# A change to a kernel

A Trainium2 kernel in Tile for eight cores. Each change is traced through the code before it is run; then its result is given, and at the end why.

## The inputs

From the reference program:

~~~python
kernel_name = 'mk_recurrent_d1_jaxref_r8_fec977'
~~~

The reference program's inputs, by name, type and shape, before any split over the cores:

~~~text
L0_attn_x: bfloat16 [1, 2048, 128]
L0_attn_Wq: bfloat16 [128, 128]
L0_attn_Wk: bfloat16 [128, 128]
L0_attn_Wv: bfloat16 [128, 128]
L0_attn_Wo: bfloat16 [128, 128]
L0_attn_gamma: bfloat16 [128]
L0_attn_beta: bfloat16 [128]
L0_ffn_ln1_w: bfloat16 [128]
L0_ffn_ln2_w: bfloat16 [128]
L0_ffn_Wq: bfloat16 [128, 128]
L0_ffn_bq: bfloat16 [128]
L0_ffn_Wk: bfloat16 [128, 32]
L0_ffn_bk: bfloat16 [32]
L0_ffn_Wv: bfloat16 [128, 32]
L0_ffn_bv: bfloat16 [32]
L0_ffn_qn_w: bfloat16 [8]
L0_ffn_kn_w: bfloat16 [8]
L0_ffn_Wg: bfloat16 [8, 8]
L0_ffn_bg: bfloat16 [8]
L0_ffn_Wo: bfloat16 [128, 128]
L0_ffn_bo: bfloat16 [128]
L0_ffn_Wr: bfloat16 [128, 8]
L0_ffn_br: bfloat16 [8]
L0_ffn_W1: bfloat16 [8, 128, 512]
L0_ffn_b1: bfloat16 [8, 512]
L0_ffn_W2: bfloat16 [8, 256, 128]
L0_ffn_b2: bfloat16 [8, 128]
~~~

## The kernel

This version passes the check below. Parts that the changes do not touch are left out, as marked.

~~~python
import numpy as np
import ml_dtypes
import concourse.bass as bass
from concourse import mybir
from contextlib import ExitStack
F32 = mybir.dt.float32
BF16 = mybir.dt.bfloat16
I32 = mybir.dt.int32
U32 = mybir.dt.uint32
ALU = mybir.AluOpType
ACTF = mybir.ActivationFunctionType
AX = mybir.AxisListType
ET = mybir.EngineType
SC = float(1.0 / np.sqrt(8.0))
BIG = 3.0e38
VORD = [0, 1, 15, 2, 14, 3, 13, 4, 12, 5, 11, 6, 10, 7, 9, 8]
VPOS = {kt: i for i, kt in enumerate(VORD)}
NA = 4
def input_shard_spec():
    return {}
def _tables():
    p = np.arange(128)
    r = p % 32
    cm = np.zeros((128, 8), np.float32)
    cm[:, 0] = r // 8 == 0
    cm[:, 1] = r // 8 == 1
    cm[:, 2] = (r == 16) | (r == 17)
    iota8 = np.broadcast_to(np.arange(8, dtype=np.float32), (128, 8))
    hm16 = (p[:, None] // 8 == np.arange(16)[None, :]).astype(np.float32)
    ident = np.eye(128, dtype=np.float32)
    cf = np.concatenate([cm, iota8, hm16, ident], 1).astype(np.float32)
    inv = 1.0 / 10000.0 ** (np.arange(0, 8, 2, dtype=np.float32) / 8)
    t = np.arange(2048, dtype=np.float32)
    fr = np.outer(t, inv.astype(np.float32)).astype(np.float32)
    cos, sin = np.cos(fr).astype(np.float32), np.sin(fr).astype(np.float32)
    cos8 = np.concatenate([cos, cos], 1)
    sin8 = np.concatenate([-sin, sin], 1)
    rep = (p[None, :] % 8 == np.arange(8)[:, None]).astype(np.float32)
    pc = np.zeros((8, 128, 80), np.float32)
    for c in range(8):
        for e in range(2):
            tt = 8 * (128 * e + p) + c
            pc[c, :, 8 * e : 8 * e + 8] = cos8[tt]
            pc[c, :, 16 + 8 * e : 24 + 8 * e] = sin8[tt]
            tt = 256 * c + 128 * e + p
            pc[c, :, 48 + 8 * e : 56 + 8 * e] = cos8[tt]
            pc[c, :, 64 + 8 * e : 72 + 8 * e] = sin8[tt]
        pc[c, :, 32:48] = p[:, None] <= 8 * np.arange(16)[None, :] + c
    return cf, ident, rep, pc
# ... lines 50 to 52 left out
    ch = []
# ... lines 54 to 65 left out
def _paired(nk, t0, q0, U):
    W = 16 * nk
# ... lines 68 to 75 left out
def seg_chunks(kind):
    if kind == "A":
        return _pack(_paired(16, 0, 0, 2))
    if kind == "F0":
        return _pack(_paired(8, 0, 0, 4))
    units = [[dict(u=(0, k), g=g, U=4, w=128, pieces=[(k, 128, 128, 0, False)]) for g in range(4)] for k in range(8)]
    return _pack(units + _paired(8, 8, 128, 4))
def kernel(tc, ins, outs):
# ... lines 84 to 91 left out
    I = lambda n: ins["L0_" + n]
    x2 = I("attn_x")[:, :, :].rearrange("o t d -> (o t) d")
    V, S, G, PE = nc.vector, nc.scalar, nc.gpsimd, nc.tensor
    with ExitStack() as st:
        cp = st.enter_context(tc.sbuf_pool(name="cp", bufs=1))
        wp = st.enter_context(tc.sbuf_pool(name="wp", bufs=2))
        pp = st.enter_context(tc.sbuf_pool(name="pp", bufs=7))
        sp = st.enter_context(tc.psum_pool(name="sp", bufs=2))
        mp = st.enter_context(tc.psum_pool(name="mp", bufs=1))
        ap_ = st.enter_context(tc.psum_pool(name="accp", bufs=1))
        st.enter_context(tc.manual_schedule(engines={ET.PE}))
        S.preload_act_table_set("natural_log_exp_and_others")
        T = lambda shape, dt, name: cp.tile(shape, dt, name=name)
        pid = nc.sync.partition_id()
        xk = T([128, 2, 128], BF16, "xk")
        xc = x2.rearrange("(c e p) d -> c p e d", c=8, p=128)
        nc.sync.dma_start(out=xk[:], in_=xc[bass.ds(pid, 1)].rearrange("o p e d -> (o p) e d"))
        xl = T([128, 2, 128], BF16, "xl")
        x8 = x2.rearrange("(e p c) d -> c p e d", c=8, p=128)
        nc.sync.dma_start(out=xl[:], in_=x8[bass.ds(pid, 1)].rearrange("o p e d -> (o p) e d"))
        pc = T([128, 80], F32, "pc")
        nc.sync.dma_start(out=pc[:], in_=pc_d[bass.ds(pid, 1)].rearrange("o p f -> (o p) f"))
        def ld(q, shape, dt, name, src):
            t = T(shape, dt, name)
            q.dma_start(out=t[:], in_=src)
            return t
        idb = ld(S, [128, 128], BF16, "idb", id_d[:, :])
        wk_ = ld(S, [128, 128], BF16, "wk_", I("attn_Wk")[:, :])
        wq_ = ld(S, [128, 128], BF16, "wq_", I("attn_Wq")[:, :])
        cf = ld(S, [128, cf_np.shape[1]], F32, "cf", cf_d[:, :])
        wf = T([128, 192], BF16, "wf")
        nc.sync.dma_start(out=wf[:, 0:128], in_=I("ffn_Wq")[:, :])
        nc.sync.dma_start(out=wf[:, 128:160], in_=I("ffn_Wk")[:, :])
        nc.sync.dma_start(out=wf[:, 160:192], in_=I("ffn_Wv")[:, :])
        wv_ = ld(nc.sync, [128, 128], BF16, "wv_", I("attn_Wv")[:, :])
        ln1 = ld(G, [128, 1], BF16, "ln1", I("ffn_ln1_w")[:].unsqueeze(1))
        bqkv = T([128, 192], BF16, "bqkv")
        G.dma_start(out=bqkv[:, 0:128], in_=I("ffn_bq")[:].partition_broadcast(128))
        G.dma_start(out=bqkv[:, 128:160], in_=I("ffn_bk")[:].partition_broadcast(128))
        G.dma_start(out=bqkv[:, 160:192], in_=I("ffn_bv")[:].partition_broadcast(128))
        qn = ld(nc.sync, [128, 8], BF16, "qn", I("ffn_qn_w")[:].partition_broadcast(128))
        kn = ld(nc.sync, [128, 8], BF16, "kn", I("ffn_kn_w")[:].partition_broadcast(128))
        bone, bm0, bm1 = cf[:, 2:3], cf[:, 0:1], cf[:, 1:2]
# ... lines 135 to 138 left out
        V.memset(eps[:, 2:3], 1e-11)
        eps5, eps6, eps11 = eps[:, 0:1], eps[:, 1:2], eps[:, 2:3]
        wkT = T([128, 2, 4, 32], BF16, "wkT")
        wqT = T([128, 2, 4, 32], BF16, "wqT")
        V.memset(wkT[:], 0.0)
        V.memset(wqT[:], 0.0)
        qtok = T([128, 2, 4, 4, 32], BF16, "qtok")
        ktok = T([128, 2, 4, 32], BF16, "ktok")
        V.memset(qtok[:], 0.0)
# ... lines 148 to 151 left out
        VA = T([128, 16, 16, 9], BF16, "VA")
        VF = T([128, 16, 4, 9], BF16, "VF")
        V.memset(VA[:, :, :, 8:9], 1.0)
        onesm = T([128, 128], BF16, "onesm")
# ... lines 156 to 158 left out
        def layernorm(x, nm):
            mv = T([128, 2, 2], F32, "mv" + nm)
            rs = T([128, 2], F32, "rs" + nm)
            o = T([128, 2, 128], BF16, "xn" + nm)
            st6 = wp.tile([128, 2, 6], F32, name="st6", tag="st6")
            for e in range(2):
                V.bn_stats(st6[:, e, :], x[:, e, :])
                V.bn_aggr(mv[:, e, :], st6[:, e, :])
            l5 = wp.tile([128, 2], F32, name="l5", tag="l5")
            l6 = wp.tile([128, 2], F32, name="l6", tag="l6")
            r1 = T([128, 2], F32, "r1" + nm)
            S.activation(l5[:], mv[:, :, 1], ACTF.Ln, bias=eps5)
            S.activation(rs[:], l5[:], ACTF.Exp, scale=-0.5)
            S.activation(l6[:], mv[:, :, 1], ACTF.Ln, bias=eps11, scale=1.0 + 1e-6)
            for e in range(2):
                V.tensor_scalar(o[:, e, :], x[:, e, :], mv[:, e, 0:1], rs[:, e : e + 1], ALU.subtract, ALU.mult)
            V.tensor_tensor(l5[:], l5[:], l6[:], ALU.subtract)
            S.activation(r1[:], l5[:], ACTF.Exp, scale=0.5)
            return mv, rs, o, r1
        mvk, rsk, xnk, r1k = layernorm(xk, "k")
        ps0 = sp.tile([128, 3, 512], F32, name="ps0", tag="s")
        ps1 = sp.tile([128, 3, 512], F32, name="ps1", tag="s")
        wps = ps0[:, 0, :].bitcast(BF16)
        PE.transpose(wps[:, 0:128], wk_[:], idb[:])
        PE.transpose(wps[:, 128:256], wq_[:], idb[:])
        S.copy(wkT[:, :, :, 0:16], wps[:, 0:128].rearrange("c (g p x) -> c p g x", g=4, p=2))
        S.copy(wqT[:, :, :, 0:16], wps[:, 128:256].rearrange("c (g p x) -> c p g x", g=4, p=2))
        xnTk = T([128, 256], BF16, "xnTk")
        xnTq = T([128, 256], BF16, "xnTq")
        K0L = T([128, 256], BF16, "K0L")
        K1L = T([128, 260], BF16, "K1L")
        QA = T([128, 2, 2, 256], BF16, "QA")
        psK, psQ = ps0[:, 1, :], ps0[:, 2, :]
        flat = lambda t, p: t[:, p].rearrange("c g x -> c (g x)")
        pt = ps1[:, 0, 0:256].bitcast(BF16)
        for e in range(2):
            PE.transpose(pt[:, 128 * e : 128 * e + 128], xnk[:, e, :], idb[:])
        V.tensor_copy(xnTk[:], pt[:, 0:256])
        PE.matmul(psK[:, 0:256], flat(wkT, 0), xnTk[:], start=True, stop=True)
        V.tensor_scalar(K0L[:], psK[:, 0:256], bone, None, ALU.add)
        mvl, rsl, xnq, r1q = layernorm(xl, "q")
        wfs = T([128, 192], BF16, "wfs")
        V.tensor_scalar(wfs[:], wf[:], ln1[:], None, ALU.mult)
        psf = ps1[:, 1, 0:384].rearrange("p (e f) -> p e f", e=2)
        for e in range(2):
            PE.matmul(psf[:, e, 128:192], xnTk[:, 128 * e : 128 * e + 128], wfs[:, 128:192], start=True, stop=True)
        for e in range(2):
            PE.transpose(pt[:, 256 + 128 * e : 384 + 128 * e], xnq[:, e, :], idb[:])
        S.copy(xnTq[:], pt[:, 256:512])
        PE.matmul(psQ[:, 0:256], flat(wqT, 0), xnTq[:], start=True, stop=True)
        S.activation(QA[:, 0, 0, :], psQ[:, 0:256], ACTF.Copy, scale=bm0)
        S.activation(QA[:, 0, 1, :], psQ[:, 0:256], ACTF.Copy, scale=bm1)
        xnG = T([128, 8, 256], BF16, "xnG")
        K0G = T([128, 8, 256], BF16, "K0G")
        K1G = T([128, 8, 260], BF16, "K1G")
        kfG = T([128, 8, 256], BF16, "kfG")
        ALLG = [list(range(8))]
        with tc.collective(replica_groups=ALLG, shared_outs=[xnG[:], K0G[:]], sems=2) as cc:
            cc.remote_dma_broadcast_einops(K0G[:], K0L[:], remote_sem=cc.sems[0], repeat="R p f -> S p R f")
            cc.remote_dma_broadcast_einops(xnG[:], xnTk[:], remote_sem=cc.sems[1], repeat="R p f -> S p R f")
            cc.wait_inc(cc.sems[0], 16, acquire=[K0G[:]])
            cc.wait_inc(cc.sems[1], 16, acquire=[xnG[:]])
        for e in range(2):
            PE.matmul(psf[:, e, 0:128], xnTq[:, 128 * e : 128 * e + 128], wfs[:, 0:128], start=True, stop=True)
        psKQ = ap_.tile([128, 512], F32, name="psKQ", tag="acc")
        PE.matmul(psKQ[:, 0:256], flat(wkT, 1), xnTk[:], start=True, stop=True)
        PE.matmul(psKQ[:, 256:512], flat(wqT, 1), xnTq[:], start=True, stop=True)
        pwv = ps1[:, 2, 0:64].bitcast(BF16)
        wvT = T([128, 128], BF16, "wvT")
        PE.transpose(pwv, wv_[:], idb[:])
        S.copy(wvT[:].rearrange("p (h d) -> p h d", d=8), pwv.rearrange("p (d h) -> p h d", h=16))
        qkv = T([128, 2, 192], F32, "qkv")
        for r1, cols in ((r1k, slice(128, 192)), (r1q, slice(0, 128))):
            for e in range(2):
                V.scalar_tensor_tensor(
                    qkv[:, e, cols], psf[:, e, cols], r1[:, e : e + 1], bqkv[:, cols], ALU.mult, ALU.add
                )
        G.memset(K1L[:, 256:260], 0.0)
        def rope(eng, lo, hi, co):
            H = (hi - lo) // 8
            n = 2 * H * 8
            t1 = wp.tile([128, 256], F32, name=f"rt1{lo}", tag=f"rt1{lo}")
            t2 = wp.tile([128, 256], F32, name=f"rt2{lo}", tag=f"rt2{lo}")
            ms = wp.tile([128, 32], F32, name=f"ms{lo}", tag=f"ms{lo}")
            sv = qkv[:, :, lo:hi].rearrange("p e (h d) -> p e h d", d=8)
            v4 = lambda t: t[:, 0:n].rearrange("p (e h d) -> p e h d", e=2, d=8)
            cb = pc[:, co : co + 16].rearrange("p (e d) -> p e d", e=2).unsqueeze(2).to_broadcast([128, 2, H, 8])
            sb = pc[:, co + 16 : co + 32].rearrange("p (e d) -> p e d", e=2).unsqueeze(2).to_broadcast([128, 2, H, 8])
            eng.tensor_tensor(v4(t1), sv, cb, ALU.mult)
            eng.tensor_tensor(v4(t2)[:, :, :, 0:4], sv[:, :, :, 4:8], sb[:, :, :, 0:4], ALU.mult)
            eng.tensor_tensor(v4(t2)[:, :, :, 4:8], sv[:, :, :, 0:4], sb[:, :, :, 4:8], ALU.mult)
            eng.tensor_tensor(t1[:, 0:n], t1[:, 0:n], t2[:, 0:n], ALU.add)
            eng.tensor_tensor(t2[:, 0:n], t1[:, 0:n], t1[:, 0:n], ALU.mult)
            V.tensor_reduce(ms[:, 0 : 2 * H], t2[:, 0:n].rearrange("p (a d) -> p a d", d=8), AX.X, ALU.add)
            S.activation(ms[:, 0 : 2 * H], ms[:, 0 : 2 * H], ACTF.Ln, bias=eps6, scale=0.125)
            S.activation(ms[:, 0 : 2 * H], ms[:, 0 : 2 * H], ACTF.Exp, scale=-0.5)
            return v4(t1), ms[:, 0 : 2 * H].rearrange("p (e h) -> p e h", e=2)
        k1, kms = rope(V, 128, 160, 48)
        V.tensor_copy(ktok[:, :, :, 8:16], qkv[:, :, 160:192].rearrange("p e (g d) -> p e g d", d=8))
        V.tensor_tensor(ktok[:, :, :, 0:8], k1, kms.unsqueeze(3).to_broadcast([128, 2, 4, 8]), ALU.mult)
        kfl = T([128, 256], BF16, "kfl")
        mask = T([128, 16], BF16, "mask")
        G.tensor_copy(mask[:], pc[:, 32:48])
        q1, qms = rope(V, 0, 128, 0)
        V.tensor_scalar(K1L[:, 0:256], psKQ[:, 0:256], bone, None, ALU.add)
        V.tensor_scalar(QA[:, 1, 0, :], psKQ[:, 256:512], bm0, None, ALU.mult)
        V.tensor_scalar(QA[:, 1, 1, :], psKQ[:, 256:512], bm1, None, ALU.mult)
        qkw = T([128, 8], F32, "qkw")
        G.tensor_tensor(qkw[:], qn[:], kn[:], ALU.mult)
        q1f = q1.rearrange("p e h d -> p (e h) d")
        V.tensor_tensor(q1f, q1f, qkw[:].unsqueeze(1).to_broadcast([128, 32, 8]), ALU.mult)
        for e in range(2):
            V.tensor_tensor(
                qtok[:, e, :, :, 0:8].rearrange("p j g d -> p g j d"),
                q1[:, e].rearrange("p (g j) d -> p g j d", g=4),
                qms[:, e].rearrange("p (g j) -> p g j", g=4).unsqueeze(3).to_broadcast([128, 4, 4, 8]),
                ALU.mult,
            )
        QF = T([128, 4, 256], BF16, "QF")
        def f_k():
            ps = mp.tile([128, 256], BF16, name="pkf", tag="m")
            for e in range(2):
                PE.transpose(ps[:, 128 * e : 128 * e + 128], ktok[:, e].rearrange("p g x -> p (g x)"), idb[:])
            V.tensor_copy(kfl[:], ps[:])
            with tc.collective(replica_groups=ALLG, shared_outs=[kfG[:], K1G[:]], sems=2) as cc:
                cc.remote_dma_broadcast_einops(kfG[:], kfl[:], remote_sem=cc.sems[0], repeat="R p f -> S p R f")
                cc.remote_dma_broadcast_einops(K1G[:], K1L[:], remote_sem=cc.sems[1], repeat="R p f -> S p R f")
                cc.wait_inc(cc.sems[0], 16, acquire=[kfG[:]])
                cc.wait_inc(cc.sems[1], 16, acquire=[K1G[:]])
        def f_q():
            ps = mp.tile([128, 4, 256], BF16, name="pqf", tag="m")
            for j in range(4):
                for e in range(2):
                    PE.transpose(ps[:, j, 128 * e : 128 * e + 128], qtok[:, e, j].rearrange("p g x -> p (g x)"), idb[:])
            V.tensor_copy(QF[:], ps[:])
        def f_v(half):
            ps = mp.tile([128, 8, 128], BF16, name="pvf", tag="m")
            for i in range(8):
                kt = 8 * half + i
                PE.transpose(ps[:, i, :], kfG[:, kt // 2, 128 * (kt % 2) : 128 * (kt % 2) + 128], idb[:])
            V.tensor_copy(
                VF[:, 8 * half : 8 * half + 8], ps[:].rearrange("p k (g x) -> p k g x", g=4)[:, :, :, 8:17]
            )
        def a_v(b):
            ps = mp.tile([128, 4, 128], F32, name="pva", tag="m")
            for i in range(4):
                kt = VORD[4 * b + i]
                PE.matmul(ps[:, i, :], xnG[:, kt // 2, 128 * (kt % 2) : 128 * (kt % 2) + 128], wvT[:], start=True, stop=True)
            V.tensor_copy(VA[:, 4 * b : 4 * b + 4, :, 0:8], ps[:].rearrange("p k (h d) -> p k h d", d=8))
# ... lines 308 to 319 left out
        b2 = ld(nc.sync, [8, 128], BF16, "b2", I("ffn_b2")[:, :])
# ... lines 321 to 323 left out
        w2 = T([128, 2, 8, 128], BF16, "w2")
        def big_loads():
            G.tensor_copy(w1[0:1, 0, 0:1], kfG[0:1, 7, 0:1])
            G.tensor_copy(w2[0:1, 0, 0, 0:1], kfG[0:1, 7, 0:1])
            nc.sync.dma_start(out=w1[:], in_=I("ffn_W1")[:, :, :].rearrange("e d f -> d e f"))
            for c in range(2):
                nc.sync.dma_start(
                    out=w2[:, c], in_=I("ffn_W2")[:, 128 * c : 128 * c + 128, :].rearrange("e p d -> p e d")
                )
        woC = T([128, 128], BF16, "woC")
        bW = T([128, 128], F32, "bW")
# ... lines 335 to 338 left out
        def prep_a():
            ps = mp.tile([128, 128], BF16, name="pwo", tag="m")
            PE.transpose(ps[:], wo_[:], idb[:])
            woS = T([128, 128], BF16, "woS")
            woT = T([128, 128], BF16, "woT")
            V.tensor_scalar(woS[:], ps[:], gam[:], None, ALU.mult)
            V.tensor_copy(woT[:], ps[:])
            betb = T([128, 128], BF16, "betb")
            G.tensor_copy(betb[:], bet[:].to_broadcast([128, 128]))
            def more():
                ps2 = mp.tile([128, 2, 128], F32, name="pwc", tag="m")
                PE.matmul(ps2[:, 0, :], onesm[:], woS[:], start=True, stop=True)
                PE.matmul(ps2[:, 1, :], betb[:], woT[:], start=True, stop=True)
                V.tensor_tensor(woC[:], woS[:], ps2[:, 0, :], ALU.subtract)
                V.tensor_copy(bW[:], ps2[:, 1, :])
            return more
        def prep_f():
            pg = mp.tile([128, 9], F32, name="pg", tag="m")
# ... lines 357 to 368 left out
        OA = T([128, 2, 128], BF16, "OA")
        OF = T([128, 2, 128], F32, "OF")
# ... lines 371 to 373 left out
        items = [(si, ch) for si, (_, _, chs) in enumerate(segs) for ch in chs]
        NI = len(items)
        seg0 = [sum(len(c) for _, _, c in segs[:i]) for i in range(len(segs) + 1)]
        Pt, pst = {}, {}
        def poff(ch, b):
            return sum(x["U"] * x["w"] for x in ch[:b])
        def scores(idx):
            si, ch = items[idx]
            br_, p, _ = segs[si]
            if br_ == "A":
                kG, Q = (K0G if p == 0 else K1G), QA[:, p]
            else:
                kG, Q = kfG, QF[:]
            pst[idx] = ps = sp.tile([128, 3, 512], F32, name="ps", tag="s")
            todo = []
            for b, bk in enumerate(ch):
                rows = slice(32 * bk["g"], 32 * bk["g"] + 32)
                U, w = bk["U"], bk["w"]
                pv = ps[:, b, 0 : U * w].rearrange("p (u c) -> p u c", u=U)
                for i, (kt, q0, n, off, _) in enumerate(bk["pieces"]):
                    todo.append((i, pv[:, :, off : off + n], rows, kt, q0, n))
            for _, o, rows, kt, q0, n in sorted(todo, key=lambda x: x[0]):
                PE.matmul(
                    o, kG[rows, kt // 2, 128 * (kt % 2) : 128 * (kt % 2) + 128], Q[rows, :, q0 : q0 + n],
                    start=True, stop=True,
                )
        def expo(idx):
            si, ch = items[idx]
            ps = pst.pop(idx)
            Pt[idx] = P = pp.tile([128, 1536], BF16, name="P", tag="P")
            tot = poff(ch, len(ch))
            if all(bk["U"] * bk["w"] == 256 for bk in ch):
                iv, ov = ps[:, 0 : len(ch), 0:256], P[:, 0:tot].rearrange("p (b c) -> p b c", c=256)
            else:
                iv, ov = ps[:].rearrange("p b c -> p (b c)")[:, 0:tot], P[:, 0:tot]
            S.activation(ov, iv, ACTF.Exp, scale=SC)
            b0 = 0
            while b0 < len(ch):
                b1_ = b0
                while b1_ < len(ch) and ch[b1_]["u"] == ch[b0]["u"]:
                    b1_ += 1
                bk = ch[b0]
                nu = (b1_ - b0) * bk["U"]
                v = P[:, poff(ch, b0) : poff(ch, b1_)].rearrange("p (u c) -> p u c", c=bk["w"])
                for _, _, _, off, diag in bk["pieces"]:
                    if diag:
                        vv = v[:, :, off : off + 16]
                        V.scalar_tensor_tensor(
                            vv, vv, BIG, mask[:].unsqueeze(1).to_broadcast([128, nu, 16]), ALU.min, ALU.mult
                        )
                b0 = b1_
# ... lines 425 to 433 left out
        def av(ui):
            _, si, blocks = units[ui]
            br_, p, _ = segs[si]
            if si not in acc_of:
                acc_of[si] = ap_.tile([128, 512], F32, name="acc", tag="acc")
# ... lines 439 to 464 left out
        def finish(si):
# ... lines 466 to 471 left out
            ot = wp.tile([128, 512], dt_, name="ot" + br_, tag="ot" + br_)
# ... lines 473 to 479 left out
            def trans():
                po = mp.tile([128, 4, 4, 32], dt_, name="po", tag="m")
# ... lines 482 to 485 left out
                rc = wp.tile([128, 4, 4], F32, name="rc", tag="rc")
# ... lines 487 to 500 left out
        g_sb = T([128, 2, 128], F32, "g_sb")
        xb = T([128, 2, 128], F32, "xb")
        def post(e):
            L = {}
            W = lambda shape, dt, name: wp.tile(shape, dt, name=name, tag=name)
            def gate_t():
                ps = mp.tile([128, 128], F32, name="pT", tag="m")
                PE.transpose(ps[:], OF[:, e, :], idf)
                L["oTb"] = oTb = W([128, 128], BF16, "oTb")
                L["oT"] = oT = W([128, 128], F32, "oT")
                V.tensor_copy(oTb[:], ps[:])
                V.tensor_copy(oT[:], ps[:])
            def gate():
                ps = mp.tile([128, 128], F32, name="pgt", tag="m")
                PE.matmul(ps[:], bd[:].rearrange("p h d -> p (h d)"), L["oTb"][:], start=True, stop=True)
                eg = W([128, 128], F32, "eg")
                S.activation(eg[:], ps[:], ACTF.Exp, bias=nbg[:], scale=-1.0)
                V.tensor_scalar(eg[:], eg[:], 1.0, None, ALU.add)
                go = W([128, 128], F32, "go")
                V.reciprocal(eg[:], eg[:])
                V.tensor_tensor(go[:], L["oT"][:], eg[:], ALU.mult)
                L["gh"] = gh = W([128, 128], BF16, "gh")
                L["gl"] = gl = W([128, 128], BF16, "gl")
                V.tensor_copy(gh[:], go[:])
                V.tensor_tensor(gl[:], go[:], gh[:], ALU.subtract)
            def wo():
                ps = mp.tile([128, 128], F32, name="pw", tag="m")
# ... lines 528 to 539 left out
            def xr_t():
                ps = mp.tile([128, 128], F32, name="pxr", tag="m")
                PE.transpose(ps[:], L["xr"][:], idf)
                L["xrT"] = xrT = W([128, 128], F32, "xrT")
                V.tensor_copy(xrT[:], ps[:])
            def router():
                ps = mp.tile([128, 8], F32, name="plg", tag="m")
# ... lines 547 to 565 left out
            def oh_t():
                ps = mp.tile([8, 128], BF16, name="poh", tag="m")
                PE.transpose(ps[:], L["oh"][:], idb[:])
                L["ohT"] = ohT = W([8, 128], BF16, "ohT")
                V.tensor_copy(ohT[:], ps[:])
            def hm(h):
                def f():
                    ps = mp.tile([128, 512], F32, name="phm", tag="m")
                    PE.matmul(
                        ps[:], L["h2b"][:], L["D"][:, 4 * h : 4 * h + 4, :].rearrange("p a b -> p (a b)"),
                        start=True, stop=True,
                    )
                    V.tensor_scalar(
                        L["hm"][:, 4 * h : 4 * h + 4, :].rearrange("p a b -> p (a b)"), ps[:], ln2[:], None, ALU.mult
                    )
                return f
            def b2s():
                ps = mp.tile([128, 128], F32, name="pb2", tag="m")
                PE.matmul(ps[:], L["ohT"][:], b2[:], start=True, stop=True)
                V.tensor_tensor(L["xr"][:], ps[:], L["xr"][:], ALU.add)
            def u(exs):
                def f():
                    if exs[0] == 0:
                        L["pu"] = mp.tile([128, 512], F32, name="pu", tag="m")
                        PE.matmul(L["pu"][:], L["ohT"][:], b1[:], start=True, stop=False)
                    ps = L["pu"]
                    for ex in exs:
                        PE.matmul(ps[:], L["hm"][:, ex, :], w1[:, ex, :], start=False, stop=ex == 7)
                    if exs[-1] == 7:
                        e2 = W([128, 256], F32, "e2")
                        S.activation(e2[:], ps[:, 256:512], ACTF.Exp, scale=-1.0)
                        V.tensor_scalar(e2[:], e2[:], 1.0, None, ALU.add)
                        L["act"] = act = W([128, 256], BF16, "actt")
                        V.reciprocal(e2[:], e2[:])
                        V.tensor_tensor(act[:], ps[:, 0:256], e2[:], ALU.mult)
                return f
            def act_t():
                ps = mp.tile([128, 256], BF16, name="pat", tag="m")
                for c in range(2):
                    PE.transpose(ps[:, 128 * c : 128 * c + 128], L["act"][:, 128 * c : 128 * c + 128], idb[:])
                L["aT"] = aT = W([128, 256], BF16, "aT")
                V.tensor_copy(aT[:], ps[:])
            def y(h):
                def f():
                    ps = mp.tile([128, 4, 128], F32, name="py", tag="m")
                    for c in range(2):
                        PE.matmul(
                            ps[:].rearrange("p a b -> p (a b)"), L["aT"][:, 128 * c : 128 * c + 128],
                            w2[:, c, 4 * h : 4 * h + 4, :].rearrange("p a b -> p (a b)"), start=c == 0, stop=c == 1,
                        )
                    xr = L["xr"]
                    for i in range(4):
                        ex = 4 * h + i
                        V.scalar_tensor_tensor(
                            xr[:], ps[:, i, :], L["ohf"][:, ex : ex + 1], xr[:], ALU.mult, ALU.add
                        )
                    if h == 1:
                        z, g = xr[:], g_sb[:, e, :]
                        S.activation(g, z, ACTF.Exp, scale=-1.0)
                        V.tensor_scalar(g, g, 1.0, None, ALU.add)
                        V.reciprocal(g, g)
                        V.tensor_tensor(g, z, g, ALU.mult)
                        G.tensor_tensor(xb[:, e, :], g, bW[:], ALU.mult)
                        G.tensor_tensor(xb[:, e, :], xb[:, e, :], xl[:, e, :], ALU.add)
                return f
            return [
                (1, gate_t), (2, gate), (4, wo), (5, xr_t), (6, router), (8, oh_t), (8, hm(0)), (9, hm(1)), (10, b2s),
                (10, u([0])), (11, u([1, 2])), (12, u([3, 4])), (13, u([5, 6])), (14, u([7])), (17, act_t),
                (18, y(0)), (19, y(1)),
            ]
        br_of = lambda si: segs[si][0]
        fill = {}
        add = lambda c, *fs: fill.setdefault(c, []).extend(fs)
        add(-1, f_k, lambda: a_v(0), f_q)
        add(0, lambda: a_v(1))
        add(NA - 1, lambda: f_v(0), big_loads)
        add(NA, lambda: f_v(1))
        more = []
        add(NA + 1, lambda: more.append(prep_a()))
        add(NA + 2, lambda: more[0]())
        add(NA + 3, prep_f)
        add(NA + 4, lambda: a_v(2))
        add(NA + 5, lambda: a_v(3))
        ui = 0
        scores(0)
        scores(1)
        expo(0)
        for f in fill[-1]:
            f()
        for c in range(NI + 1):
            if c + 1 < NI:
                expo(c + 1)
            if c + 2 < NI:
                scores(c + 2)
            for f in fill.get(c, []):
                f()
            lag = 2 if c < NI - 1 else 1
            while ui < len(units) and units[ui][0] <= c - lag:
                av(ui)
                si = units[ui][1]
                ui += 1
                if ui < len(units) and units[ui][1] != si:
                    for f in finish(si):
                        add(c + 1, f)
                    if br_of(si) == "F":
                        for d, f in post(segs[si][1]):
                            add(c + 1 + d, f)
        for c in sorted(fill):
            if c > NI:
                for f in fill[c]:
                    f()
        for f in finish(len(segs) - 1):
            f()
        st6a = wp.tile([128, 2, 6], F32, name="st6a", tag="st6")
# ... lines 680 to 683 left out
        OT = T([128, 2, 128], BF16, "OT")
        tg = T([128, 2, 128], F32, "tg")
        pO = sp.tile([128, 3, 512], F32, name="pO", tag="s")
        pt = pO[:, 0, 0:128].bitcast(BF16).rearrange("p (e t) -> p e t", e=2)
# ... lines 688 to 701 left out
        with tc.collective(replica_groups=ALLG, shared_outs=[every[0][:], every[1][:]], sems=2) as cc:
# ... lines 703 to 706 left out
            for e in range(2):
                cc.wait_inc(cc.sems[e], 16, acquire=[every[e][:]])
        for e in range(2):
            (nc.sync if e == 0 else nc.scalar).dma_start(out=ov[e], in_=every[e][:])
~~~

## The check

Each version is built for the chip and then run in the instruction-level simulator with its race detector on. The run must end, and the outputs must be finite and agree with the reference within bounds. A version can fail by a data race, a semaphore race, a deadlock, NaN or inf, wrong values, a read of memory that it has not written, or a refusal by the build. The simulator fills memory that was never written with NaN and refuses most reads of bytes that still belong to an earlier tile. Tile gives a tile its slot at its first write; tiles of one tag take their slots in the order in which the code first writes them, while other ready work may be reordered; a deadlock over slots is found when the kernel is built.

## Change 1, to the kernel above

~~~diff
--- before.py
+++ after.py
@@ -15,7 +15,7 @@
 BIG = 3.0e38
 VORD = [0, 1, 15, 2, 14, 3, 13, 4, 12, 5, 11, 6, 10, 7, 9, 8]
 VPOS = {kt: i for i, kt in enumerate(VORD)}
-NA = 4
+NA = 5
 def input_shard_spec():
     return {}
 def _tables():
@@ -99,8 +99,7 @@
         sp = st.enter_context(tc.psum_pool(name="sp", bufs=2))
         mp = st.enter_context(tc.psum_pool(name="mp", bufs=1))
         ap_ = st.enter_context(tc.psum_pool(name="accp", bufs=1))
-        st.enter_context(tc.manual_schedule(engines={ET.PE}))
-        S.preload_act_table_set("natural_log_exp_and_others")
+        st.enter_context(tc.manual_schedule(engines={ET.PE, ET.Activation, ET.DVE}))
         T = lambda shape, dt, name: cp.tile(shape, dt, name=name)
         pid = nc.sync.partition_id()
         xk = T([128, 2, 128], BF16, "xk")
@@ -119,6 +118,7 @@
         wk_ = ld(S, [128, 128], BF16, "wk_", I("attn_Wk")[:, :])
         wq_ = ld(S, [128, 128], BF16, "wq_", I("attn_Wq")[:, :])
         cf = ld(S, [128, cf_np.shape[1]], F32, "cf", cf_d[:, :])
+        S.preload_act_table_set("natural_log_exp_and_others")
         wf = T([128, 192], BF16, "wf")
         nc.sync.dma_start(out=wf[:, 0:128], in_=I("ffn_Wq")[:, :])
         nc.sync.dma_start(out=wf[:, 128:160], in_=I("ffn_Wk")[:, :])
@@ -142,9 +142,7 @@
         wqT = T([128, 2, 4, 32], BF16, "wqT")
         V.memset(wkT[:], 0.0)
         V.memset(wqT[:], 0.0)
-        qtok = T([128, 2, 4, 4, 32], BF16, "qtok")
         ktok = T([128, 2, 4, 32], BF16, "ktok")
-        V.memset(qtok[:], 0.0)
         V.memset(ktok[:], 0.0)
         V.memset(ktok[:, :, :, 16:18], 1.0)
         zb = T([128, 512], BF16, "zb")
@@ -152,129 +150,158 @@
         VA = T([128, 16, 16, 9], BF16, "VA")
         VF = T([128, 16, 4, 9], BF16, "VF")
         V.memset(VA[:, :, :, 8:9], 1.0)
+        qtok = T([128, 2, 4, 4, 32], BF16, "qtok")
+        V.memset(qtok[:], 0.0)
         onesm = T([128, 128], BF16, "onesm")
         V.memset(onesm[:], 1.0 / 128)
         ones1 = T([1, 128], BF16, "ones1")
         V.memset(ones1[:], 1.0)
-        def layernorm(x, nm):
-            mv = T([128, 2, 2], F32, "mv" + nm)
-            rs = T([128, 2], F32, "rs" + nm)
-            o = T([128, 2, 128], BF16, "xn" + nm)
-            st6 = wp.tile([128, 2, 6], F32, name="st6", tag="st6")
-            for e in range(2):
-                V.bn_stats(st6[:, e, :], x[:, e, :])
-                V.bn_aggr(mv[:, e, :], st6[:, e, :])
-            l5 = wp.tile([128, 2], F32, name="l5", tag="l5")
-            l6 = wp.tile([128, 2], F32, name="l6", tag="l6")
-            r1 = T([128, 2], F32, "r1" + nm)
-            S.activation(l5[:], mv[:, :, 1], ACTF.Ln, bias=eps5)
-            S.activation(rs[:], l5[:], ACTF.Exp, scale=-0.5)
-            S.activation(l6[:], mv[:, :, 1], ACTF.Ln, bias=eps11, scale=1.0 + 1e-6)
-            for e in range(2):
-                V.tensor_scalar(o[:, e, :], x[:, e, :], mv[:, e, 0:1], rs[:, e : e + 1], ALU.subtract, ALU.mult)
-            V.tensor_tensor(l5[:], l5[:], l6[:], ALU.subtract)
-            S.activation(r1[:], l5[:], ACTF.Exp, scale=0.5)
-            return mv, rs, o, r1
-        mvk, rsk, xnk, r1k = layernorm(xk, "k")
+        class LN:
+            def __init__(self, x, nm):
+                self.x = x
+                self.mv = T([128, 2, 2], F32, "mv" + nm)
+                self.rs = T([128, 2], F32, "rs" + nm)
+                self.r1 = T([128, 2], F32, "r1" + nm)
+                self.o = T([128, 2, 128], BF16, "xn" + nm)
+                self.st6 = T([128, 2, 6], F32, "st6" + nm)
+                self.l5 = T([128, 2], F32, "l5" + nm)
+                self.l6 = T([128, 2], F32, "l6" + nm)
+            def stats(self):
+                for e in range(2):
+                    V.bn_stats(self.st6[:, e, :], self.x[:, e, :])
+                for e in range(2):
+                    V.bn_aggr(self.mv[:, e, :], self.st6[:, e, :])
+            def rstd(self):
+                S.activation(self.l5[:], self.mv[:, :, 1], ACTF.Ln, bias=eps5)
+                S.activation(self.l6[:], self.mv[:, :, 1], ACTF.Ln, bias=eps11, scale=1.0 + 1e-6)
+                S.activation(self.rs[:], self.l5[:], ACTF.Exp, scale=-0.5)
+            def norm(self):
+                for e in range(2):
+                    V.tensor_scalar(
+                        self.o[:, e, :], self.x[:, e, :], self.mv[:, e, 0:1], self.rs[:, e : e + 1],
+                        ALU.subtract, ALU.mult,
+                    )
+                V.tensor_tensor(self.l5[:], self.l5[:], self.l6[:], ALU.subtract)
+            def rms(self):
+                S.activation(self.r1[:], self.l5[:], ACTF.Exp, scale=0.5)
+        lk, lq = LN(xk, "k"), LN(xl, "q")
+        mvl, rsl = lq.mv, lq.rs
         ps0 = sp.tile([128, 3, 512], F32, name="ps0", tag="s")
         ps1 = sp.tile([128, 3, 512], F32, name="ps1", tag="s")
+        psF = mp.tile([128, 2, 192], F32, name="psF", tag="m")
+        psKQ = ap_.tile([128, 512], F32, name="psKQ", tag="acc")
+        psK, psQ = ps0[:, 1, 0:256], ps0[:, 2, 0:256]
         wps = ps0[:, 0, :].bitcast(BF16)
-        PE.transpose(wps[:, 0:128], wk_[:], idb[:])
-        PE.transpose(wps[:, 128:256], wq_[:], idb[:])
-        S.copy(wkT[:, :, :, 0:16], wps[:, 0:128].rearrange("c (g p x) -> c p g x", g=4, p=2))
-        S.copy(wqT[:, :, :, 0:16], wps[:, 128:256].rearrange("c (g p x) -> c p g x", g=4, p=2))
+        pt = ps1[:, 0, 0:256].bitcast(BF16)
+        pwv = ps1[:, 2, 0:64].bitcast(BF16)
         xnTk = T([128, 256], BF16, "xnTk")
         xnTq = T([128, 256], BF16, "xnTq")
         K0L = T([128, 256], BF16, "K0L")
         K1L = T([128, 260], BF16, "K1L")
         QA = T([128, 2, 2, 256], BF16, "QA")
-        psK, psQ = ps0[:, 1, :], ps0[:, 2, :]
-        flat = lambda t, p: t[:, p].rearrange("c g x -> c (g x)")
-        pt = ps1[:, 0, 0:256].bitcast(BF16)
-        for e in range(2):
-            PE.transpose(pt[:, 128 * e : 128 * e + 128], xnk[:, e, :], idb[:])
-        V.tensor_copy(xnTk[:], pt[:, 0:256])
-        PE.matmul(psK[:, 0:256], flat(wkT, 0), xnTk[:], start=True, stop=True)
-        V.tensor_scalar(K0L[:], psK[:, 0:256], bone, None, ALU.add)
-        mvl, rsl, xnq, r1q = layernorm(xl, "q")
         wfs = T([128, 192], BF16, "wfs")
-        V.tensor_scalar(wfs[:], wf[:], ln1[:], None, ALU.mult)
-        psf = ps1[:, 1, 0:384].rearrange("p (e f) -> p e f", e=2)
-        for e in range(2):
-            PE.matmul(psf[:, e, 128:192], xnTk[:, 128 * e : 128 * e + 128], wfs[:, 128:192], start=True, stop=True)
-        for e in range(2):
-            PE.transpose(pt[:, 256 + 128 * e : 384 + 128 * e], xnq[:, e, :], idb[:])
-        S.copy(xnTq[:], pt[:, 256:512])
-        PE.matmul(psQ[:, 0:256], flat(wqT, 0), xnTq[:], start=True, stop=True)
-        S.activation(QA[:, 0, 0, :], psQ[:, 0:256], ACTF.Copy, scale=bm0)
-        S.activation(QA[:, 0, 1, :], psQ[:, 0:256], ACTF.Copy, scale=bm1)
+        wvT = T([128, 128], BF16, "wvT")
+        qkv = T([128, 2, 192], F32, "qkv")
+        kfl = T([128, 256], BF16, "kfl")
+        mask = T([128, 16], BF16, "mask")
+        qkw = T([128, 8], F32, "qkw")
+        QF = T([128, 4, 256], BF16, "QF")
         xnG = T([128, 8, 256], BF16, "xnG")
         K0G = T([128, 8, 256], BF16, "K0G")
         K1G = T([128, 8, 260], BF16, "K1G")
         kfG = T([128, 8, 256], BF16, "kfG")
         ALLG = [list(range(8))]
+        flat = lambda t, p: t[:, p].rearrange("c g x -> c (g x)")
+        G.memset(K1L[:, 256:260], 0.0)
+        PE.transpose(wps[:, 0:128], wk_[:], idb[:])
+        PE.transpose(wps[:, 128:256], wq_[:], idb[:])
+        S.copy(wkT[:, :, :, 0:16], wps[:, 0:128].rearrange("c (g p x) -> c p g x", g=4, p=2))
+        S.copy(wqT[:, :, :, 0:16], wps[:, 128:256].rearrange("c (g p x) -> c p g x", g=4, p=2))
+        lk.stats()
+        lk.rstd()
+        lq.stats()
+        lq.rstd()
+        lk.norm()
+        lk.rms()
+        for e in range(2):
+            PE.transpose(pt[:, 128 * e : 128 * e + 128], lk.o[:, e, :], idb[:])
+        V.tensor_copy(xnTk[:], pt[:, 0:256])
+        PE.matmul(psK, flat(wkT, 0), xnTk[:], start=True, stop=True)
+        lq.norm()
+        lq.rms()
+        V.tensor_scalar(K0L[:], psK, bone, None, ALU.add)
+        for e in range(2):
+            PE.transpose(pt[:, 256 + 128 * e : 384 + 128 * e], lq.o[:, e, :], idb[:])
+        S.copy(xnTq[:], pt[:, 256:512])
+        V.tensor_scalar(wfs[:], wf[:], ln1[:], None, ALU.mult)
+        for e in range(2):
+            PE.matmul(psF[:, e, 128:192], xnTk[:, 128 * e : 128 * e + 128], wfs[:, 128:192], start=True, stop=True)
+        PE.matmul(psQ, flat(wqT, 0), xnTq[:], start=True, stop=True)
+        S.activation(QA[:, 0, 0, :], psQ, ACTF.Copy, scale=bm0)
+        S.activation(QA[:, 0, 1, :], psQ, ACTF.Copy, scale=bm1)
         with tc.collective(replica_groups=ALLG, shared_outs=[xnG[:], K0G[:]], sems=2) as cc:
             cc.remote_dma_broadcast_einops(K0G[:], K0L[:], remote_sem=cc.sems[0], repeat="R p f -> S p R f")
             cc.remote_dma_broadcast_einops(xnG[:], xnTk[:], remote_sem=cc.sems[1], repeat="R p f -> S p R f")
             cc.wait_inc(cc.sems[0], 16, acquire=[K0G[:]])
             cc.wait_inc(cc.sems[1], 16, acquire=[xnG[:]])
         for e in range(2):
-            PE.matmul(psf[:, e, 0:128], xnTq[:, 128 * e : 128 * e + 128], wfs[:, 0:128], start=True, stop=True)
-        psKQ = ap_.tile([128, 512], F32, name="psKQ", tag="acc")
+            PE.matmul(psF[:, e, 0:128], xnTq[:, 128 * e : 128 * e + 128], wfs[:, 0:128], start=True, stop=True)
+        PE.transpose(pwv, wv_[:], idb[:])
+        S.copy(wvT[:].rearrange("p (h d) -> p h d", d=8), pwv.rearrange("p (d h) -> p h d", h=16))
         PE.matmul(psKQ[:, 0:256], flat(wkT, 1), xnTk[:], start=True, stop=True)
         PE.matmul(psKQ[:, 256:512], flat(wqT, 1), xnTq[:], start=True, stop=True)
-        pwv = ps1[:, 2, 0:64].bitcast(BF16)
-        wvT = T([128, 128], BF16, "wvT")
-        PE.transpose(pwv, wv_[:], idb[:])
-        S.copy(wvT[:].rearrange("p (h d) -> p h d", d=8), pwv.rearrange("p (d h) -> p h d", h=16))
-        qkv = T([128, 2, 192], F32, "qkv")
-        for r1, cols in ((r1k, slice(128, 192)), (r1q, slice(0, 128))):
+        def proj(r1, cols):
             for e in range(2):
                 V.scalar_tensor_tensor(
-                    qkv[:, e, cols], psf[:, e, cols], r1[:, e : e + 1], bqkv[:, cols], ALU.mult, ALU.add
+                    qkv[:, e, cols], psF[:, e, cols], r1[:, e : e + 1], bqkv[:, cols], ALU.mult, ALU.add
                 )
-        G.memset(K1L[:, 256:260], 0.0)
-        def rope(eng, lo, hi, co):
-            H = (hi - lo) // 8
-            n = 2 * H * 8
-            t1 = wp.tile([128, 256], F32, name=f"rt1{lo}", tag=f"rt1{lo}")
-            t2 = wp.tile([128, 256], F32, name=f"rt2{lo}", tag=f"rt2{lo}")
-            ms = wp.tile([128, 32], F32, name=f"ms{lo}", tag=f"ms{lo}")
-            sv = qkv[:, :, lo:hi].rearrange("p e (h d) -> p e h d", d=8)
-            v4 = lambda t: t[:, 0:n].rearrange("p (e h d) -> p e h d", e=2, d=8)
-            cb = pc[:, co : co + 16].rearrange("p (e d) -> p e d", e=2).unsqueeze(2).to_broadcast([128, 2, H, 8])
-            sb = pc[:, co + 16 : co + 32].rearrange("p (e d) -> p e d", e=2).unsqueeze(2).to_broadcast([128, 2, H, 8])
-            eng.tensor_tensor(v4(t1), sv, cb, ALU.mult)
-            eng.tensor_tensor(v4(t2)[:, :, :, 0:4], sv[:, :, :, 4:8], sb[:, :, :, 0:4], ALU.mult)
-            eng.tensor_tensor(v4(t2)[:, :, :, 4:8], sv[:, :, :, 0:4], sb[:, :, :, 4:8], ALU.mult)
-            eng.tensor_tensor(t1[:, 0:n], t1[:, 0:n], t2[:, 0:n], ALU.add)
-            eng.tensor_tensor(t2[:, 0:n], t1[:, 0:n], t1[:, 0:n], ALU.mult)
-            V.tensor_reduce(ms[:, 0 : 2 * H], t2[:, 0:n].rearrange("p (a d) -> p a d", d=8), AX.X, ALU.add)
-            S.activation(ms[:, 0 : 2 * H], ms[:, 0 : 2 * H], ACTF.Ln, bias=eps6, scale=0.125)
-            S.activation(ms[:, 0 : 2 * H], ms[:, 0 : 2 * H], ACTF.Exp, scale=-0.5)
-            return v4(t1), ms[:, 0 : 2 * H].rearrange("p (e h) -> p e h", e=2)
-        k1, kms = rope(V, 128, 160, 48)
+        class Rope:
+            def __init__(self, lo, hi, co):
+                H = (hi - lo) // 8
+                self.n = n = 2 * H * 8
+                self.t1 = T([128, n], F32, f"rt1{lo}")
+                self.t2 = T([128, n], F32, f"rt2{lo}")
+                self.ms = T([128, 2 * H], F32, f"ms{lo}")
+                self.sv = qkv[:, :, lo:hi].rearrange("p e (h d) -> p e h d", d=8)
+                self.v4 = lambda t: t[:].rearrange("p (e h d) -> p e h d", e=2, d=8)
+                bc = lambda a: a.rearrange("p (e d) -> p e d", e=2).unsqueeze(2).to_broadcast([128, 2, H, 8])
+                self.cb, self.sb = bc(pc[:, co : co + 16]), bc(pc[:, co + 16 : co + 32])
+            def rot(self):
+                t1, t2, sv, sb = self.v4(self.t1), self.v4(self.t2), self.sv, self.sb
+                V.tensor_tensor(t1, sv, self.cb, ALU.mult)
+                V.tensor_tensor(t2[:, :, :, 0:4], sv[:, :, :, 4:8], sb[:, :, :, 0:4], ALU.mult)
+                V.tensor_tensor(t2[:, :, :, 4:8], sv[:, :, :, 0:4], sb[:, :, :, 4:8], ALU.mult)
+                V.tensor_tensor(self.t1[:], self.t1[:], self.t2[:], ALU.add)
+                V.tensor_tensor(self.t2[:], self.t1[:], self.t1[:], ALU.mult)
+                V.tensor_reduce(self.ms[:], self.t2[:].rearrange("p (a d) -> p a d", d=8), AX.X, ALU.add)
+            def rms(self):
+                S.activation(self.ms[:], self.ms[:], ACTF.Ln, bias=eps6, scale=0.125)
+                S.activation(self.ms[:], self.ms[:], ACTF.Exp, scale=-0.5)
+                return self.v4(self.t1), self.ms[:].rearrange("p (e h) -> p e h", e=2)
+        proj(lk.r1, slice(128, 192))
+        rk, rq = Rope(128, 160, 48), Rope(0, 128, 0)
+        rk.rot()
+        k1, kms = rk.rms()
         V.tensor_copy(ktok[:, :, :, 8:16], qkv[:, :, 160:192].rearrange("p e (g d) -> p e g d", d=8))
+        proj(lq.r1, slice(0, 128))
         V.tensor_tensor(ktok[:, :, :, 0:8], k1, kms.unsqueeze(3).to_broadcast([128, 2, 4, 8]), ALU.mult)
-        kfl = T([128, 256], BF16, "kfl")
-        mask = T([128, 16], BF16, "mask")
         G.tensor_copy(mask[:], pc[:, 32:48])
-        q1, qms = rope(V, 0, 128, 0)
-        V.tensor_scalar(K1L[:, 0:256], psKQ[:, 0:256], bone, None, ALU.add)
-        V.tensor_scalar(QA[:, 1, 0, :], psKQ[:, 256:512], bm0, None, ALU.mult)
-        V.tensor_scalar(QA[:, 1, 1, :], psKQ[:, 256:512], bm1, None, ALU.mult)
-        qkw = T([128, 8], F32, "qkw")
         G.tensor_tensor(qkw[:], qn[:], kn[:], ALU.mult)
-        q1f = q1.rearrange("p e h d -> p (e h) d")
-        V.tensor_tensor(q1f, q1f, qkw[:].unsqueeze(1).to_broadcast([128, 32, 8]), ALU.mult)
-        for e in range(2):
-            V.tensor_tensor(
-                qtok[:, e, :, :, 0:8].rearrange("p j g d -> p g j d"),
-                q1[:, e].rearrange("p (g j) d -> p g j d", g=4),
-                qms[:, e].rearrange("p (g j) -> p g j", g=4).unsqueeze(3).to_broadcast([128, 4, 4, 8]),
-                ALU.mult,
-            )
-        QF = T([128, 4, 256], BF16, "QF")
+        def kq1():
+            V.tensor_scalar(K1L[:, 0:256], psKQ[:, 0:256], bone, None, ALU.add)
+            V.tensor_scalar(QA[:, 1, 0, :], psKQ[:, 256:512], bm0, None, ALU.mult)
+            V.tensor_scalar(QA[:, 1, 1, :], psKQ[:, 256:512], bm1, None, ALU.mult)
+        def q_tok():
+            q1, qms = rq.rms()
+            q1f = q1.rearrange("p e h d -> p (e h) d")
+            V.tensor_tensor(q1f, q1f, qkw[:].unsqueeze(1).to_broadcast([128, 32, 8]), ALU.mult)
+            for e in range(2):
+                V.tensor_tensor(
+                    qtok[:, e, :, :, 0:8].rearrange("p j g d -> p g j d"),
+                    q1[:, e].rearrange("p (g j) d -> p g j d", g=4),
+                    qms[:, e].rearrange("p (g j) -> p g j", g=4).unsqueeze(3).to_broadcast([128, 4, 4, 8]),
+                    ALU.mult,
+                )
         def f_k():
             ps = mp.tile([128, 256], BF16, name="pkf", tag="m")
             for e in range(2):
@@ -407,6 +434,9 @@
             else:
                 iv, ov = ps[:].rearrange("p b c -> p (b c)")[:, 0:tot], P[:, 0:tot]
             S.activation(ov, iv, ACTF.Exp, scale=SC)
+        def masks(idx):
+            ch = items[idx][1]
+            P = Pt[idx]
             b0 = 0
             while b0 < len(ch):
                 b1_ = b0
@@ -513,11 +543,13 @@
             def gate():
                 ps = mp.tile([128, 128], F32, name="pgt", tag="m")
                 PE.matmul(ps[:], bd[:].rearrange("p h d -> p (h d)"), L["oTb"][:], start=True, stop=True)
-                eg = W([128, 128], F32, "eg")
+                L["eg"] = eg = W([128, 128], F32, "eg")
                 S.activation(eg[:], ps[:], ACTF.Exp, bias=nbg[:], scale=-1.0)
+            def gate2():
+                eg = L["eg"]
                 V.tensor_scalar(eg[:], eg[:], 1.0, None, ALU.add)
+                V.reciprocal(eg[:], eg[:])
                 go = W([128, 128], F32, "go")
-                V.reciprocal(eg[:], eg[:])
                 V.tensor_tensor(go[:], L["oT"][:], eg[:], ALU.mult)
                 L["gh"] = gh = W([128, 128], BF16, "gh")
                 L["gl"] = gl = W([128, 128], BF16, "gl")
@@ -579,10 +611,6 @@
                         L["hm"][:, 4 * h : 4 * h + 4, :].rearrange("p a b -> p (a b)"), ps[:], ln2[:], None, ALU.mult
                     )
                 return f
-            def b2s():
-                ps = mp.tile([128, 128], F32, name="pb2", tag="m")
-                PE.matmul(ps[:], L["ohT"][:], b2[:], start=True, stop=True)
-                V.tensor_tensor(L["xr"][:], ps[:], L["xr"][:], ALU.add)
             def u(exs):
                 def f():
                     if exs[0] == 0:
@@ -594,17 +622,23 @@
                     if exs[-1] == 7:
                         e2 = W([128, 256], F32, "e2")
                         S.activation(e2[:], ps[:, 256:512], ACTF.Exp, scale=-1.0)
-                        V.tensor_scalar(e2[:], e2[:], 1.0, None, ALU.add)
-                        L["act"] = act = W([128, 256], BF16, "actt")
-                        V.reciprocal(e2[:], e2[:])
-                        V.tensor_tensor(act[:], ps[:, 0:256], e2[:], ALU.mult)
+                        L["e2"] = e2
                 return f
+            def act2():
+                e2 = L["e2"]
+                V.tensor_scalar(e2[:], e2[:], 1.0, None, ALU.add)
+                L["act"] = act = W([128, 256], BF16, "actt")
+                V.reciprocal(e2[:], e2[:])
+                V.tensor_tensor(act[:], L["pu"][:, 0:256], e2[:], ALU.mult)
             def act_t():
-                ps = mp.tile([128, 256], BF16, name="pat", tag="m")
+                pb = mp.tile([128, 512], F32, name="pat", tag="m")
+                ps = pb[:, 0:128].bitcast(BF16)
                 for c in range(2):
                     PE.transpose(ps[:, 128 * c : 128 * c + 128], L["act"][:, 128 * c : 128 * c + 128], idb[:])
+                PE.matmul(pb[:, 128:256], L["ohT"][:], b2[:], start=True, stop=True)
                 L["aT"] = aT = W([128, 256], BF16, "aT")
-                V.tensor_copy(aT[:], ps[:])
+                V.tensor_copy(aT[:], ps)
+                V.tensor_tensor(L["xr"][:], pb[:, 128:256], L["xr"][:], ALU.add)
             def y(h):
                 def f():
                     ps = mp.tile([128, 4, 128], F32, name="py", tag="m")
@@ -622,24 +656,26 @@
                     if h == 1:
                         z, g = xr[:], g_sb[:, e, :]
                         S.activation(g, z, ACTF.Exp, scale=-1.0)
-                        V.tensor_scalar(g, g, 1.0, None, ALU.add)
-                        V.reciprocal(g, g)
-                        V.tensor_tensor(g, z, g, ALU.mult)
-                        G.tensor_tensor(xb[:, e, :], g, bW[:], ALU.mult)
-                        G.tensor_tensor(xb[:, e, :], xb[:, e, :], xl[:, e, :], ALU.add)
                 return f
+            def silu():
+                z, g = L["xr"][:], g_sb[:, e, :]
+                V.tensor_scalar(g, g, 1.0, None, ALU.add)
+                V.reciprocal(g, g)
+                V.tensor_tensor(g, z, g, ALU.mult)
+                G.tensor_tensor(xb[:, e, :], g, bW[:], ALU.mult)
+                G.tensor_tensor(xb[:, e, :], xb[:, e, :], xl[:, e, :], ALU.add)
             return [
-                (1, gate_t), (2, gate), (4, wo), (5, xr_t), (6, router), (8, oh_t), (8, hm(0)), (9, hm(1)), (10, b2s),
-                (10, u([0])), (11, u([1, 2])), (12, u([3, 4])), (13, u([5, 6])), (14, u([7])), (17, act_t),
-                (18, y(0)), (19, y(1)),
+                (1, gate_t), (2, gate), (3, gate2), (4, wo), (5, xr_t), (6, router), (7, oh_t), (8, hm(0)), (9, hm(1)),
+                (10, u([0, 1])), (11, u([2, 3])), (12, u([4, 5])), (13, u([6, 7])), (14, act2), (16, act_t),
+                (17, y(0)), (18, y(1)), (19, silu),
             ]
         br_of = lambda si: segs[si][0]
         fill = {}
         add = lambda c, *fs: fill.setdefault(c, []).extend(fs)
-        add(-1, f_k, lambda: a_v(0), f_q)
-        add(0, lambda: a_v(1))
-        add(NA - 1, lambda: f_v(0), big_loads)
-        add(NA, lambda: f_v(1))
+        add(0, q_tok, kq1, f_q)
+        add(1, lambda: a_v(1))
+        add(NA - 2, lambda: f_v(0))
+        add(NA - 1, lambda: f_v(1), big_loads)
         more = []
         add(NA + 1, lambda: more.append(prep_a()))
         add(NA + 2, lambda: more[0]())
@@ -649,17 +685,18 @@
         ui = 0
         scores(0)
         scores(1)
+        f_k()
+        rq.rot()
         expo(0)
-        for f in fill[-1]:
-            f()
+        a_v(0)
         for c in range(NI + 1):
+            if c < NI:
+                masks(c)
             if c + 1 < NI:
                 expo(c + 1)
             if c + 2 < NI:
                 scores(c + 2)
-            for f in fill.get(c, []):
-                f()
-            lag = 2 if c < NI - 1 else 1
+            lag = 1
             while ui < len(units) and units[ui][0] <= c - lag:
                 av(ui)
                 si = units[ui][1]
@@ -670,6 +707,8 @@
                     if br_of(si) == "F":
                         for d, f in post(segs[si][1]):
                             add(c + 1 + d, f)
+            for f in fill.get(c, []):
+                f()
         for c in sorted(fill):
             if c > NI:
                 for f in fill[c]:
~~~

### Trace

**Step 1. Hunks in order.**
- `NA` 4→5: fill positions, and perhaps segment lengths in an unprinted line.
- `manual_schedule` now covers PE, Activation and DVE; the table preload moves after the `cf` load.
- The `qtok` memset moves later.
- `layernorm` becomes class `LN`, with `cp` tiles instead of `wp` tiles.
- `psf` (in `ps1`) becomes `psF` in `mp`, tag "m"; `psKQ` (tag "acc") is declared earlier.
- The `K1L[:, 256:260]` memset moves up; `rope` becomes class `Rope`.
- The `K1L`/`QA[:, 1]` writes move into `kq1()`, the `qtok` writes into `q_tok()`.
- `expo` is split into `expo` and `masks`.
- `gate2`, `act2` and `silu` are split out; `b2s` is merged into `act_t`.
- Fill table: `add(0, q_tok, kq1, f_q)`; `f_k()`, `rq.rot()` and `a_v(0)` are called directly; lag becomes 1; fills run after `av`.

**Step 2. Layernorm.** `stats` writes `mv`; `rstd` reads `mv` and writes `l5`, `l6`, `rs`; `norm` reads `rs`, writes `o`, then subtracts `l6` from `l5`; `rms` reads the difference. The order is stats, rstd, norm, rms for each of k and q, and `rs` is computed from `l5` before `norm` overwrites it. Each name has its writer first.

**Step 3. PSUM space and `psF`.** `sp` holds 2 slots of 3 banks, `mp` 1 and `accp` 1: 8 banks. `psF` is 2·192·4 = 1536 bytes, one bank. Its k columns and q columns are separate matmuls with `start=True, stop=True`, none of which accumulates onto another. The Trainium skill says a `first_mm` matmul clears bits and not data, so the earlier k columns survive. Both `proj` calls read `psF` before the next "m" tile, `pkf`, is first written.

**Step 4. Can the in-order DVE block on "acc" or "s"?** Trip c=0: `masks(0)`, `expo(1)`, `scores(2)`, no `av` because no unit has index ≤ -1, then fill[0] = `q_tok`, `kq1`, `f_q`. `kq1` holds the last reads of `psKQ`. Trip c=1 may call `av`, whose `acc` tile takes that slot after those reads. `scores(0)` and `scores(1)` need `ps0` and `ps1`, whose readers (the `wkT`, `wqT`, `K0L`, `xnTk`, `xnTq`, `QA[:, 0]` and `wvT` copies) are all earlier in the code. `scores(2)` needs only `expo(0)` to be done. There is no cycle in the printed prologue.

**Step 5. Who writes `K1L`, and who reads it first?** Writers:
- `G.memset(K1L[:, 256:260], 0.0)` covers only the last four columns.
- `V.tensor_scalar(K1L[:, 0:256], psKQ[:, 0:256], bone, None, ALU.add)` is now inside `kq1()`.

Reader: `f_k`, whose body no hunk alters, still holds `cc.remote_dma_broadcast_einops(K1G[:], K1L[:], remote_sem=cc.sems[1], repeat="R p f -> S p R f")`. It takes all 260 columns.

Before the change, the V write stood in straight-line code ahead of `fill[-1]`, where `f_k` ran. The calls are now `scores(0)`, `scores(1)`, `f_k()`, `rq.rot()`, `expo(0)`, `a_v(0)`, and only then the loop. `kq1` is in `add(0, ...)`, so it runs at the end of trip c=0.

**Step 6. Could dependency tracking put the write first anyway?** Tile tracks dependencies by access history as the code is traced. At `f_k` the only recorded write to `K1L` is the memset of columns 256 to 259. The broadcast therefore depends on that memset alone. The later `kq1` write sees a prior read and is ordered after it as a write-after-read. The order is thus fixed in the wrong direction: on any schedule the broadcast reads columns 0 to 255 first. No other printed line writes `K1L`, and `K1L` is a `cp` tile with its own name, so no earlier tile supplies the bytes. Of 260·2 = 520 bytes per partition, 512 were never written.

**Step 7. What follows from it.** The simulator fills such bytes with NaN. They would reach all eight slots of `K1G`, and the p=1 scores take `kG` as `K1G`. So NaN would reach `expo` for the p=1 heads if the read itself were let through. The root event is the read by the DMA, before any arithmetic touches the data.

**Step 8. Does the same displacement hit other buffers?** `kfl` is written in `f_k` from `ktok`, which is finished before `f_k`. `QF` is written by `f_q`, listed after `q_tok` in fill[0]. `QA[:, 1]` is written by `kq1` at c=0 and read only by p=1 scores. `a_v(0)` runs before the loop, so it precedes `av`. `wvT` precedes `a_v(0)`. Whether later `a_v(2)`, at NA+4 = 9, precedes its `av` readers depends on the segment list and on `_pack`, which are left out.

**Step 9. The post pieces.** `gate2` at 3 precedes `wo` at 4. `act2` at 14 reads `L["pu"]` after the last `u` at 13. `act_t` at 16 writes a transpose into columns 0 to 127 of its tile and the `b2` matmul into columns 128 to 255; nothing accumulates, and the `first_mm` clear leaves data alone. `xr` gains the `b2` term before `y` at 17. `silu` at 19 follows `y(1)` at 18. Whether another "m" tile falls between 13 and 14 in a blocking order depends on `finish` and the unprinted schedule.

**Step 10. Weighing.** One fault is certain on every schedule: `f_k` sends `K1L` before `kq1` fills it. It comes in the prologue. NaN in the scores would be its consequence. The forecast is a failure as a read of memory never written, with NaN on the way as the next most likely label.

Verdict before the run: it reads memory that it has not written, or goes out of bounds (chance of passing: 4 in 100).

### Result

The version read memory that it had not written, or went out of bounds.

~~~text
concourse.bass_interp.WorkerFailure: Worker process crashed during simulation: 2 (exit code 1), 5 (exit code 1)
Worker 2 raised RuntimeError: Attempt to read data for sbuf tensor K1L_190 (id: 46) accessed memory that's partially uninitialized
(The other workers' errors are in this exception's `raised`, and on stderr.)
~~~

## Trying a fix

Steps 5 and 6 found it: the message's `K1L_190` is the `cp` tile `K1L`, partially initialized by the memset of columns 256 to 259 when `f_k` broadcasts all 260. Workers 2 and 5 are named, but only worker 2's error is printed. The broadcast needs columns 0 to 255 written first; the `QA[:, 1]` writes can stay in `kq1`.

~~~diff
--- before.py
+++ after.py
@@ -289,5 +289,4 @@
         G.tensor_tensor(qkw[:], qn[:], kn[:], ALU.mult)
         def kq1():
-            V.tensor_scalar(K1L[:, 0:256], psKQ[:, 0:256], bone, None, ALU.add)
             V.tensor_scalar(QA[:, 1, 0, :], psKQ[:, 256:512], bm0, None, ALU.mult)
             V.tensor_scalar(QA[:, 1, 1, :], psKQ[:, 256:512], bm1, None, ALU.mult)
@@ -686,4 +685,5 @@
         scores(0)
         scores(1)
+        V.tensor_scalar(K1L[:, 0:256], psKQ[:, 0:256], bone, None, ALU.add)
         f_k()
         rq.rot()
~~~

The write now precedes the broadcast in the code, so the send waits for all of `K1L`. Its sources, `psKQ` and `bone`, are complete by then, and the in-order DVE gains no circular wait. The remaining reads of `psKQ` still precede the first `acc`. No tile or semaphore is added. The remaining risk lies in the left-out segment list and `finish`, where `NA = 5`, lag 1 or the regrouped fills could reveal a second fault; that is the smaller likelihood. Chance of passing: 84 in 100.

The patched version passed the check.

The run confirms that the write placed before `f_k()` is enough in the simulator, and that `NA = 5`, the lag of 1 and the regrouped fills hid no second fault that the check sees; the patched version was not run on a chip. The patch cures the fault. It gives up one part of the change, the deferral of the `K1L` write to trip c=0: the DVE now does it before the `kfl` copy. No further place needs mending.

## Why change 1 failed

Step 6's rule decides the case: a read gets its bytes from writes traced before it, and Tile orders by that access history, so a write traced later waits for the read. The order of the calls comes from the code; the message confirms that `K1L` was read while only part of it was written.

A chip would be harmed: by the code's order it would broadcast whatever bytes lay in SBUF as keys for the p=1 scores (not run).

The trace in hindsight. The forecast was right, and by the true cause. Step 5 decided it by listing the writers of `K1L` against the unchanged send in `f_k`; step 6 fixed the direction of the order. The counts hold: 260·2 = 520 bytes, 512 unwritten, `psF` 1536 bytes, 8 banks. Step 8 (`a_v(2)` at 9) and step 9 (other "m" tiles) rested on left-out lines and were marked so; the patched version keeps those lines, so its pass settles both doubts for the simulator. Step 8 did not ask whether a p=1 score is traced before `kq1`, although `scores(0)`, `scores(1)` and `scores(2)` all are; that rests on the left-out segment list too, and the pass settles it in the same way, since a read of the unwritten `QA[:, 1]` would have been refused. Step 7's path to NaN was not run, since the read itself was refused.

To carry over. When a change moves a buffer's write into a function called later, find every reader, sends in unchanged functions included, and compare the order in which the calls are traced.
